# A change to a kernel

A Trainium2 kernel in raw Bass. Each change is traced through the code before it is run; then its result is given, and at the end why.

## The inputs

From the reference program:

~~~python
kernel_name = 'mk_decoder_postln_d2_seqx_r4_91c077'
~~~

The reference program's inputs, by name, type and shape:

~~~text
x: float32 [8, 256, 512]
ctx_2048: float32 [8, 256, 512]
mask_BxSxS2_ff0: float32 [8, 256, 256]
L0_attn_Wq: float32 [512, 2048]
L0_attn_Wk: float32 [512, 1024]
L0_attn_Wv: float32 [512, 1024]
L0_attn_Wg: float32 [512, 8]
L0_attn_Wc: float32 [2048, 512]
L0_attn_bc: float32 [512]
L0_ffn_w_router: float32 [512, 128]
L0_ffn_w_gate: float32 [512, 2048]
L0_ffn_w_up: float32 [512, 2048]
L0_ffn_w_down: float32 [256, 512]
L0_ffn_amplitudes: float32 [128, 8, 2]
L0_ffn_expert_scale: float32 [128]
L0_ffn_shared_w_gate: float32 [512, 512]
L0_ffn_shared_w_up: float32 [512, 512]
L0_ffn_shared_w_down: float32 [512, 512]
L1_attn_Wq: float32 [512, 512]
L1_attn_Wk: float32 [128, 512]
L1_attn_Wv: float32 [128, 512]
L1_attn_memory: float32 [128, 128]
L1_attn_memory_norm: float32 [128, 1]
L1_attn_memory_weight: float32 [1]
L1_xattn_wq: float32 [512, 512]
L1_xattn_bq: float32 [512]
L1_xattn_wk: float32 [512, 512]
L1_xattn_bk: float32 [512]
L1_xattn_wv: float32 [512, 512]
L1_xattn_bv: float32 [512]
L1_xattn_wo: float32 [512, 512]
L1_xattn_bo: float32 [512]
L1_ffn_router_w: float32 [8, 512]
L1_ffn_down_w: float32 [8, 16, 512]
L1_ffn_up_w: float32 [8, 512, 16]
~~~

## The kernel

This version passes the check below. Parts that the changes do not touch are left out, as marked.

~~~python
from contextlib import ExitStack
import numpy as np
import concourse.bass as bass
from concourse import mybir
F32 = mybir.dt.float32
F32R = mybir.dt.float32r
BF16 = mybir.dt.bfloat16
I32 = mybir.dt.int32
ALU = mybir.AluOpType
ACTF = mybir.ActivationFunctionType
AX = mybir.AxisListType
NT = 16
NP = 4
KC = 4
MAGIC = 12582912.0
NEG = -1.0e30
class Queue:
    def __init__(self, sem):
        self.sem, self.n, self.ops, self.seen, self.last = sem, 0, [], {}, None
    def wait(self, *tokens):
        for t in tokens:
            if t is None:
                continue
            sem, value = t
            if self.seen.get(sem.name, 0) < value:
                self.seen[sem.name] = value
                self.ops.append(["wait", (sem, value), {}, None])
    def put(self, name, *a, **k):
        self.ops.append([name, a, k, None])
        self.last = self.ops[-1]
    def mark(self):
        if self.last is None:
            return None
        if self.last[3] is None:
            self.n += 1
            self.last[3] = (self.sem, 1, self.n)
        return (self.sem, self.last[3][2])
    def step(self):
        t = self.mark()
        self.wait(t)
        return t
    def replay(self, calls, eng):
        for name, a, k, inc in self.ops:
            if name == "wait":
                eng.wait_ge(a[0], a[1])
                continue
            i = calls[name](*a, **k)
            if inc is not None:
                i.then_inc(inc[0], inc[1])
class Banks:
    def __init__(self, pe):
        self.pe, self.busy, self.free, self.age, self.clock = pe, [False] * 8, [()] * 8, list(range(-8, 0)), 0
    def take(self, n=1):
        starts = [b for b in range(0, 8, n) if not any(self.busy[b:b + n])]
        b = min(starts, key=lambda s: (n == 1 and not self.busy[s ^ 1], max(self.age[s:s + n])))
        for i in range(b, b + n):
            self.busy[i] = True
            self.pe.wait(*self.free[i])
        return b
    def give(self, b, n, *tokens):
        self.clock += 1
        for i in range(b, b + n):
            self.busy[i], self.free[i], self.age[i] = False, tokens, self.clock
def decoder(nc, d, out):
    ctx = ExitStack()
    with ctx:
        sems = [0]
        def sem(name):
            return ctx.enter_context(nc.semaphore(name))
        PE, ACT, DVE, POOL, SP = (Queue(sem(n)) for n in ("s_pe", "s_act", "s_dve", "s_pool", "s_sp"))
        QS = (PE, ACT, DVE, POOL)
        PS = ctx.enter_context(nc.psum_tensor("PS", [128, 8, 512], F32))
        banks = Banks(PE)
        def load(dst, src, after=()):
            SP.wait(*after)
            sems[0] += 1
            s = sem(f"s_d{sems[0]}")
            SP.put("dma", dst, src)
            SP.last[3] = (s, 16, 16)
            return (s, 16)
        def tensor(stack, name, shape, dt=F32):
            return stack.enter_context(nc.sbuf_tensor(name, shape, dt))
        def fence():
            marks = [q.mark() for q in QS]
            for q in (*QS, SP):
                q.wait(*[m for m in marks if m is not None and not (q is not SP and m[0].name == q.sem.name)])
            return marks
        xN = tensor(ctx, "xN", [128, NT, 512])
        soB = tensor(ctx, "soB", [128, 512])
        sw = tensor(ctx, "sw", [128, 4])
        so = tensor(ctx, "so", [128, 4])
        idF = tensor(ctx, "idF", [128, 128])
        onesF = tensor(ctx, "onesF", [128, 128])
        idB = tensor(ctx, "idB", [128, 128], BF16)
        onesel = tensor(ctx, "onesel", [128, 4, 32])
        st = tensor(ctx, "st", [128, 4, 6])
        mv = tensor(ctx, "mv", [128, 4, 2])
        nv = tensor(ctx, "nv", [128, 4])
        ny = tensor(ctx, "ny", [128, 4])
        na = tensor(ctx, "na", [128, 4])
        nb = tensor(ctx, "nb", [128, 4])
        tx = [None] * NT
        POOL.put("memset", idF[:, :], 0.0)
        POOL.put("memset", onesF[:, :], 1.0)
        POOL.put("memset", onesel[:, :, :], 0.0)
        POOL.step()
        POOL.put("affine_select", out=idF[:, :], in_=idF[:, :], compare_op=ALU.not_equal, fill=1.0,
# ... lines 108 to 112 left out
        t_const = POOL.mark()
        def split(dh, dl, src, *after, lo=None):
            ACT.wait(*after)
            ACT.put("activation", dh, src, ACTF.Copy)
            th = ACT.mark()
            q = lo or DVE
            q.wait(th, *after)
            q.put("tensor_tensor", dl, src, dh.bitcast(F32), ALU.subtract)
            return th, q.mark()
        def mm3(o, s, m, first, last, pick_s, pick_m):
            sh, sl = s
            mh, ml = m
            for i, (a, b) in enumerate(((sh, mh), (sh, ml), (sl, mh))):
                PE.put("matmul", o, pick_s(a), pick_m(b), start=first and i == 0, stop=last and i == 2)
        def norm_parts(tiles):
            n = len(tiles)
            def stats():
                for i, t in enumerate(tiles):
                    DVE.wait(tx[t])
                    DVE.put("bn_stats", st[:, i, :], xN[:, t, :])
                DVE.step()
                for i, t in enumerate(tiles):
                    DVE.put("bn_aggr", mv[:, i, :], st[:, i, :])
                DVE.step()
                DVE.put("tensor_scalar", nv[:, 0:n], mv[:, 0:n, 1], 1e-5, None, ALU.add)
                DVE.step()
            def seed():
                DVE.put("tensor_scalar", ny[:, 0:n].bitcast(I32), nv[:, 0:n].bitcast(I32), -0.5, float(0x5f3759df),
                        ALU.mult, ALU.add)
                DVE.step()
                newton(2)
            def newton(times):
                for _ in range(times):
                    DVE.put("tensor_tensor", na[:, 0:n], ny[:, 0:n], ny[:, 0:n], ALU.mult)
                    DVE.step()
                    DVE.put("scalar_tensor_tensor", out=nb[:, 0:n], in0=na[:, 0:n], scalar=-0.5, in1=nv[:, 0:n],
                            op0=ALU.mult, op1=ALU.mult)
                    DVE.step()
                    DVE.put("scalar_tensor_tensor", out=ny[:, 0:n], in0=nb[:, 0:n], scalar=1.5, in1=ny[:, 0:n],
                            op0=ALU.add, op1=ALU.mult)
                    DVE.step()
            def apply(q):
                q.wait(DVE.mark())
                for i, t in enumerate(tiles):
                    q.put("tensor_scalar", xN[:, t, :], xN[:, t, :], mv[:, i, 0:1], ny[:, i:i + 1],
                          ALU.subtract, ALU.mult)
                    tx[t] = q.mark()
                return tx[t]
            return stats, seed, lambda: newton(2), apply
        def norm(tiles, *after):
            DVE.wait(*after)
            a, b, c, e = norm_parts(tiles)
            a()
            b()
            c()
            e(DVE)
        def norm_fins(pairs_of):
            parts, last = {}, [None]
            def first(j):
                tiles = pairs_of(j)
                if tiles:
                    parts[j] = norm_parts(tiles)
                    DVE.wait(last[0])
                    parts[j][0]()
            def then(i):
                def f(j):
                    if j in parts:
                        parts[j][i]()
                return f
            def end(j):
                if j in parts:
                    last[0] = parts[j][3](POOL)
            return first, then(1), then(2), end
        def add_to_x(t, src, *after):
            DVE.wait(tx[t], *after)
            DVE.put("tensor_tensor", xN[:, t, :], src, xN[:, t, :], ALU.add)
            tx[t] = DVE.mark()
            return tx[t]
        def turn(tiles, kc):
            b = banks.take()
            PE.wait(t_const)
            for i, t in enumerate(tiles):
                PE.wait(tx[t])
                PE.put("transpose", PS[:, b, i * 128:(i + 1) * 128], xN[:, t, kc * 128:(kc + 1) * 128], idF[:, :])
            return b, PE.mark()
        def turn_split(p, tX, XH, XL):
            toks = []
            for kc in range(KC):
                b, t = turn(range(4 * p, 4 * p + 4), kc)
                c = slice(512 * p, 512 * p + 512)
                th, tl = split(XH[:, kc, c], XL[:, kc, c], PS[:, b, :], t)
                banks.give(b, 1, tl)
                toks += [th, tl]
            tX[p] = toks
        def drive(J, prep, s1, rows, st, pv, pv_at, fins, pv_lag=2, lead=15):
            acts = {}
            def at(slot, order, f, *a):
                acts.setdefault(slot, []).append((order, len(acts), f, a))
            for j in range(J):
                base = 8 * j
                for i, f in enumerate(prep(j)):
                    at(base - lead + i, 6 + i, f)
                for u, o in enumerate((0, 0, 1, 2, 2, 3, 4, 4)):
                    at(base - 8 + o, 0 if u in (0, 2, 3, 5, 6) else 2, s1, j, u)
                at(base - 3, 4, rows, j)
                for u in range(8):
                    at(base + u, 1, st, j, u)
                for g, u in enumerate(pv_at):
                    at(base + u + pv_lag, 3, pv, j, g)
                for lag, f in fins:
# ... lines 223 to 226 left out
        keyed, row_room = {}, []
        def sends(key, pairs, *after):
            SP.wait(*after)
            if key not in keyed:
                keyed[key] = [sem("s_k%d" % len(keyed)), 0]
            k = keyed[key]
            for dst, src in pairs:
                SP.put("dma", dst, src)
                k[1] += 16
                SP.last[3] = (k[0], 16, k[1])
            return (k[0], k[1])
        def add_pool(t, cols, src, *after):
            POOL.wait(tx[t], *after)
            POOL.put("tensor_tensor", xN[:, t, cols], src, xN[:, t, cols], ALU.add)
            tx[t] = POOL.mark()
            return tx[t]
        def turn_batch(j, XH, XL, done, *after):
            s = {}
            def high():
                b = s["b"] = banks.take(2)
                PE.wait(t_const, tx[2 * j], tx[2 * j + 1])
                for k in range(4):
                    for i in (0, 1):
                        PE.put("transpose", PS[:, b + k // 2, 256 * (k % 2) + 128 * i:256 * (k % 2) + 128 * i + 128],
                               xN[:, 2 * j + i, k * 128:k * 128 + 128], idF[:, :])
                s["v"] = PS[:, b:b + 2, :].rearrange("p k (a n) -> p (k a) n", a=2)
                ACT.wait(PE.mark(), *after)
                ACT.put("activation", XH[:, :, :], s["v"], ACTF.Copy)
                s["t"] = ACT.mark()
            def low():
                DVE.wait(s["t"], *after)
                DVE.put("tensor_tensor", XL[:, :, :], s["v"], XH[:, :, :].bitcast(F32), ALU.subtract)
                t = DVE.mark()
                banks.give(s["b"], 2, t)
                done(s["t"], t)
            return high, low
        def stack_q(key, z, QH, QL, *after):
            return sends(key, [(z[32 * r:32 * r + 32, :, :].rearrange("r (m i) t -> r i m t", i=4)[:, i, :, :].bitcast(F32),
                                s[32 * i:32 * i + 32, :, :].bitcast(F32))
                               for r, s in enumerate((QH, QH, QL)) for i in range(4)], *after)
        def maxima(key, M, mh, ml, z, t, *after):
# ... lines 268 to 274 left out
            th = ACT.mark()
            DVE.wait(th, *after)
            DVE.put("scalar_tensor_tensor", out=ml[:, :], in0=PS[0:16, b, 0:256], scalar=-1.0, in1=mh[:, :].bitcast(F32),
                    op0=ALU.mult, op1=ALU.subtract)
            tl = DVE.mark()
            banks.give(b, 1, tl)
            r = nc.dram_tensor("rows%d" % len(row_room), (2, 16, 256), F32, kind="Internal").ap()
# ... lines 282 to 284 left out
        def finish32(bd, dT, *after):
            ACT.wait(PE.mark(), *after)
            ACT.put("activation", dT[:, :], PS[:, bd, 0:256], ACTF.Copy)
            banks.give(bd, 1, ACT.mark())
            return ACT.mark()
# ... lines 290 to 309 left out
        with ExitStack() as ph:
            W = lambda name, shape, dt=F32: tensor(ph, name, shape, dt)
            XH, XL = W("aXH", [128, KC, 2048], F32R), W("aXL", [128, KC, 2048], F32R)
            gQK, gV, gC = W("gQK", [128, KC, 384]), W("gV", [128, KC, 256]), W("gC", [128, 2, 512])
            QKH, QKL = W("QKH", [128, KC, 384], F32R), W("QKL", [128, KC, 384], F32R)
            VH, VL = W("VH", [128, KC, 256], F32R), W("VL", [128, KC, 256], F32R)
            CH, CL = W("CH", [128, 2, 512], F32R), W("CL", [128, 2, 512], F32R)
            V = W("V", [128, NT, 2, 130])
            qk = W("qk", [128, 3, 512])
            A = W("A", [128, 2, 3, 128])
            E = W("E", [128, 2, 384])
# ... lines 321 to 326 left out
            MSK, UT, DM = W("MSK", [128, 128]), W("UT", [128, 256]), W("DM", [128, 2, 128])
# ... lines 328 to 345 left out
            def residual(p):
                t = load(xN[:, 4 * p:4 * p + 4, :], d["x"][:, 4 * p:4 * p + 4, :])
                for i in range(4 * p, 4 * p + 4):
                    POOL.wait(t, t_bc)
                    POOL.put("tensor_tensor", xN[:, i, :], xN[:, i, :], bc[:, :], ALU.add)
                    tx[i] = POOL.mark()
# ... lines 352 to 399 left out
            def weights_qk(t, *after):
                ACT.wait(*after)
                POOL.wait(*after)
                t_w["qk"] = split(QKH[:, :, :], QKL[:, :, :], gQK[:, :, :], t, lo=POOL)
            def weights_v(t, *after):
                ACT.wait(*after)
                POOL.wait(*after)
                t_w["v"] = split(VH[:, :, :], VL[:, :, :], gV[:, :, :], t, lo=POOL)
            def weights_c(t, *after):
                ACT.wait(*after)
                POOL.wait(*after)
                t_w["c"] = split(CH[:, :, :], CL[:, :, :], gC[:, :, :], t, lo=POOL)
# ... lines 412 to 414 left out
            S = {"qkb": None, "B": None, "E": None, "C": [None, None], "D": None, "Er": None, "yN": [None, None],
# ... lines 416 to 418 left out
            SC = 128.0 ** -0.5
# ... lines 420 to 569 left out
            N = len(steps)
# ... lines 571 to 598 left out
        with ExitStack() as ph:
            W = lambda name, shape, dt=F32: tensor(ph, name, shape, dt)
            QH, QL = W("cQH", [128, KC, 256], F32R), W("cQL", [128, KC, 256], F32R)
            qs = [W(f"cqs{i}", [98, 16, 256], F32R) for i in range(3)]
            ks = [W(f"cks{i}", [98, 16, 256], F32R) for i in range(3)]
            kr = [W(f"ckr{i}", [96, 8, 256]) for i in range(2)]
            V = [W(f"cV{i}", [128, 2, 512]) for i in range(3)]
            PT = [W(f"cPT{i}", [128, 2, 384]) for i in range(6)]
            nT, dT = W("cnT", [128, 4, 256]), W("cdT", [128, 256])
            M = [W(f"cM{i}", [128, 2, 16]) for i in range(2)]
# ... lines 609 to 612 left out
            NG, NGT = W("NG", [128, 128], BF16), W("NGT", [128, 256], BF16)
# ... lines 614 to 628 left out
            T = {}
            tkr = [(), ()]
            def prep(j):
                z = j % 3
                def loads():
                    T["V", j] = sends(("cV", z), [(V[z][:, :, :], d["c"][:, 2 * j:2 * j + 2, :])], T.get(("pv", j - 3)))
                    for c in (0, 1):
                        T["kr", c] = sends(("ckr", c), [(kr[c][32 * r:32 * r + 32, :, :],
                                                        d["cS"][:, 8 * c:8 * c + 8, 256 * j:256 * j + 256])
                                                       for r in range(3)], *tkr[c])
                def stack(*toks):
                    T["q", j] = stack_q(("cq", z), qs[z], QH, QL, *toks, T.get(("st", j - 3)))
                def turned(i):
                    if i == 0:
                        T["tb"] = turn_batch(j, QH, QL, stack, T.get(("q", j - 1)))
                    T["tb"][i]()
                def ones():
                    POOL.put("memset", ks[z][96:98, :, :].bitcast(F32), 1.0)
                    T["on", z] = POOL.step()
                def keys(c):
                    h = slice(8 * c, 8 * c + 8)
                    ACT.wait(T["kr", c], T.get(("st", j - 3)))
                    ACT.put("activation", ks[z][0:96, h, :], kr[c][:, :, :], ACTF.Copy)
                    th = ACT.mark()
                    POOL.wait(th, T["kr", c], POOL.mark())
                    POOL.put("tensor_tensor", ks[z][32:64, h, :], kr[c][32:64, :, :], ks[z][32:64, h, :].bitcast(F32),
                             ALU.subtract)
                    tl = POOL.step()
                    tkr[c] = (th, tl)
                    T["k", j, c] = (th, tl)
                return [loads, lambda: turned(0), lambda: turned(1), lambda: keys(0), lambda: keys(1)] + ([ones] if j < 3 else [])
            def s1(j, u):
                z = j % 3
                b = banks.take(2)
                PE.wait(T["q", j], *T["k", j, u // 4], t_ng)
                for a in (0, 1):
                    h = 2 * u + a
                    for q in (0, 1):
                        PE.put("matmul", PS[:, b + a, 256 * q:256 * q + 256], qs[z][0:96, h, 128 * q:128 * q + 128],
                               ks[z][0:96, h, :], start=True, stop=True, skip_group_check=True)
                        PE.put("matmul", PS[:, b + a, 384 * q:384 * q + 128], idB[:, :], NG[:, :],
                               start=False, stop=True, skip_group_check=True)
# ... lines 671 to 675 left out
            def rows(j):
                T["m", j], T["r", j] = maxima(("cr", 0), M[j % 2], mh, ml, qs[j % 3], T["s", j], T.get(("r", j - 1)),
                                              T.get(("st", j - 3)))
            def stt(j, u):
# ... lines 680 to 682 left out
                for a in (0, 1):
                    h = 2 * u + a
                    PE.put("matmul", PS[:, b + a, 0:256], ks[z][0:98, h, 128:256], qs[z][0:98, h, :],
                           start=True, stop=True, skip_group_check=True)
                    PE.put("matmul", PS[:, b + a, 256:512], ks[z][0:98, h, 0:128], qs[z][0:98, h, :],
                           start=False, stop=True, skip_group_check=True)
                    PE.put("matmul", PS[:, b + a, 128:384], idB[:, :], NGT[:, :],
# ... lines 690 to 693 left out
                ACT.wait(t, T.get(("pt", n - 6)))
                ACT.put("activation", PT[n % 6][:, :, :], PS[:, b:b + 2, 128:512], ACTF.Exp, scale=SC2)
                T["e", n] = ACT.mark()
                banks.give(b, 2, T["e", n])
# ... lines 698 to 718 left out
            def den(j):
                T["d", j] = finish32(T["den"], dT, T.get(("f", j - 1)))
            def fin(j):
                T["f", j] = quotient32(nT, dT, rc, oN, T["n", j], T["d", j], T.get(("x", j - 1)))
                for q in (0, 1):
                    T["x", j] = add_pool(2 * j + q, slice(0, 512), oN[:, q, :, :].rearrange("p h c -> p (h c)"), DVE.mark())
# ... lines 725 to 727 left out
        with ExitStack() as ph:
            W = lambda name, shape, dt=F32: tensor(ph, name, shape, dt)
            XH, XL = W("bXH", [128, KC, 2048], F32R), W("bXL", [128, KC, 2048], F32R)
            sg = [W(f"sg{i}", [128, KC, 512]) for i in range(2)]
            WH = [W(f"WH{i}", [128, KC, 512], F32R) for i in range(2)]
            WL = [W(f"WL{i}", [128, KC, 512], F32R) for i in range(2)]
# ... lines 734 to 737 left out
            DH, DL = W("DH", [128, 6, 512], F32R), W("DL", [128, 6, 512], F32R)
# ... lines 739 to 769 left out
            def route(p):
                nonlocal tlT
                b = banks.take()
                PE.wait(*tr, *tX[p])
                for kc in range(KC):
                    mm3(PS[:, b, :], (rH, rL), (XH, XL), kc == 0, kc == KC - 1,
                        lambda a: a[:, kc, :], lambda a: a[:, kc, 512 * p:512 * p + 512])
                ACT.wait(PE.mark(), tlT)
                ACT.put("activation", lT[:, :, :], PS[:, b, :].rearrange("p (a c) -> p a c", a=4), ACTF.Copy)
                t = ACT.mark()
                banks.give(b, 1, t)
                return t
# ... lines 782 to 851 left out
            def fetch(k):
                name, i = names[k]
                src = d[name] if i is None else d[name][i]
                tl_[k] = load(sg[k % 2][:, :, :], src, after=tw[k - 2] if k >= 2 else tr)
            def split_w(k):
                ACT.wait(tdone[k - 2] if k >= 2 else t_router if k else None)
                POOL.wait(tdone[k - 2] if k >= 2 else t_router if k else None)
                tw[k] = split(WH[k % 2][:, :, :], WL[k % 2][:, :, :], sg[k % 2][:, :, :], tl_[k], lo=POOL)
            n = 0
            def tile(k, t):
                nonlocal n
                b = banks.take()
                PE.wait(*tw[k], *tX[t // 4])
                for kc in range(KC):
                    mm3(PS[:, b, :], (XH, XL), (WH[k % 2], WL[k % 2]), kc == 0, kc == KC - 1,
# ... lines 867 to 889 left out
            def scale_first(p):
                for t in range(4 * p, 4 * p + 4):
                    DVE.wait(DVE.mark())
                    DVE.put("tensor_scalar", mixed[:, t, :], mixed[:, t, :], cf[:, t, 0:1], None, ALU.mult)
                    tmx[t] = DVE.mark()
# ... lines 895 to 936 left out
            def down(t, toks):
                nonlocal tT
                b = banks.take()
                PE.wait(*toks, *td_)
                for c in range(6):
                    mm3(PS[:, b, :], (tH, tL), (DH, DL), c == 0, c == 5, lambda a: a[:, c, :], lambda a: a[:, c, :])
                tT = PE.mark()
                banks.give(b, 1, add_to_x(t, PS[:, b, :], tT))
                if t % 4 == 3:
                    norm(range(t - 3, t + 1))
            hs = {}
            def shared_in(t):
                b = banks.take(2)
                for a_, k in ((0, 8), (1, 9)):
                    PE.wait(*tw[k])
                    for kc in range(KC):
                        mm3(PS[:, b + a_, :], (XH, XL), (WH[k % 2], WL[k % 2]), kc == 0, kc == KC - 1,
# ... lines 954 to 964 left out
            def turned(t):
                z = t % 2
                b = banks.take(2)
                PE.wait(hs[t], tmx[t])
                for c in range(2):
                    PE.put("transpose", PS[:, b, 128 * c:128 * c + 128], mixed[:, t, 128 * c:128 * c + 128], idF[:, :])
                for c in range(4):
                    PE.put("transpose", PS[:, b + 1, 128 * c:128 * c + 128], s2[z][:, 128 * c:128 * c + 128], idF[:, :])
                tm = PE.mark()
                ts2[z] = tm
                ACT.wait(tT)
                DVE.wait(tT)
                toks = [*split(tH[:, 0:2, :], tL[:, 0:2, :], PS[:, b, 0:256].rearrange("p (a c) -> p a c", a=2), tm)]
                toks += split(tH[:, 2:6, :], tL[:, 2:6, :], PS[:, b + 1, :].rearrange("p (a c) -> p a c", a=4), tm)
                banks.give(b, 2, *toks)
                return toks
# ... lines 981 to 988 left out
        with ExitStack() as ph:
            W = lambda name, shape, dt=F32: tensor(ph, name, shape, dt)
            WH, WL = W("aWH", [128, KC, 768], F32R), W("aWL", [128, KC, 768], F32R)
            PT = W("aPT", [128, 6, 2, 512])
            wst = PT[:, :, :, :].rearrange("p a b c -> p (a b c)")[:, 0:3072].rearrange("p (k n) -> p k n", k=4)
            XH = [W(f"aXH{i}", [128, KC, 256], F32R) for i in range(2)]
            XL = [W(f"aXL{i}", [128, KC, 256], F32R) for i in range(2)]
            QH, QL = W("aQH", [128, 2, 256], F32R), W("aQL", [128, 2, 256], F32R)
            KH, KL = W("aKH", [128, 256], F32R), W("aKL", [128, 256], F32R)
            qr, e1, sgm = W("aqr", [128, 2, 256]), W("ae1", [128, 2, 256]), W("sgm", [128, 2, 256])
            vT = W("avT", [128, 256])
            qs = [W(f"aqs{i}", [98, 8, 2, 256], F32R) for i in range(3)]
            ks = [W(f"aks{i}", [98, 8, 256], F32R) for i in range(2)]
            V = [W(f"aV{i}", [128, 2, 8, 32]) for i in range(2)]
            nT = W("anT", [128, 2, 512])
            M = [W(f"aM{i}", [128, 2, 16]) for i in range(2)]
            mh, ml = W("amh", [16, 256], F32R), W("aml", [16, 256], F32R)
            oN, am = W("aoN", [128, 2, 2, 8, 16]), W("aam", [128, 2, 2, 128])
            rc, rc2 = W("arc", [128, 2, 16, 1]), W("arc2", [128, 2, 16, 1])
            rm, rm2 = W("arm", [128, 2, 2, 1]), W("arm2", [128, 2, 2, 1])
            mem = W("mem", [128, 130])
            mw, w1, w0 = W("amw", [128, 1]), W("aw1", [128, 1]), W("aw0", [128, 1])
            zq = nc.dram_tensor("zq", (16, 2, 128, 2, 256), F32, kind="Internal").ap()
            zk = nc.dram_tensor("zk", (8, 2, 128, 256), F32, kind="Internal").ap()
            t1 = load(wst[:, :, :], d["aw"])
            t2 = load(mem[:, 0:128], d["mem"])
            t3 = load(mem[:, 128:129], d["memn"])
            t4 = load(mw[:, :], d["memw"].rearrange("(a n) -> a n", a=1).broadcast_to([128, 1]))
            t_on = {}
            for z, q in enumerate((DVE, POOL)):
                q.put("memset", ks[z][0:96, :, :].bitcast(F32), 0.0)
                q.step()
                q.put("memset", ks[z][96:98, :, :].bitcast(F32), 1.0)
                q.step()
                q.put("memset", V[z][:, :, :, 16:32], 0.0)
                q.step()
                q.put("memset", V[z][:, :, :, 16:17], 1.0)
                t_on["k", z] = t_on["v", z] = q.step()
                q.put("memset", qs[z][0:96, :, :, :].bitcast(F32), 0.0)
                t_on["q", z] = q.step()
            POOL.put("memset", qs[2][0:96, :, :, :].bitcast(F32), 0.0)
            t_on["q", 2] = POOL.step()
            ACT.wait(t4)
            ACT.put("activation", w1[:, :], mw[:, :], ACTF.Exp, scale=-1.0)
            DVE.wait(ACT.mark())
            DVE.put("tensor_scalar", w1[:, :], w1[:, :], 1.0, None, ALU.add)
            DVE.step()
            DVE.put("reciprocal", w1[:, :], w1[:, :])
            DVE.step()
            DVE.put("tensor_scalar", w0[:, :], w1[:, :], -1.0, 1.0, ALU.mult, ALU.add)
            DVE.step()
            tw = split(WH[:, :, :], WL[:, :, :], wst[:, :, :], t1)
            T = {("pt", -1): tw[1]}
            def prep(j):
                bt, mp, z, y = j // 2, j % 2, j % 3, (j // 2) % 2
                def turned(i):
                    if i == 0:
                        T["tb"] = turn_batch(bt, XH[y], XL[y], lambda *t: T.update({("X", bt): t}), T.get(("xu", bt - 2)))
                    T["tb"][i]()
                def project(ms, b):
                    PE.wait(*tw, *T["X", bt])
                    for i, m in enumerate(ms):
                        for kc in range(KC):
                            mm3(PS[:, b, 256 * i:256 * i + 256], (WH, WL), (XH[y], XL[y]), kc == 0, kc == KC - 1,
                                lambda a: a[:, kc, 128 * m:128 * m + 128], lambda a: a[:, kc, :])
                    T["xu", bt] = PE.mark()
                    return T["xu", bt]
                def keys():
                    b = banks.take()
                    t = project((4, 5), b)
                    ACT.wait(t, T.get(("kr", bt - 1)))
                    DVE.wait(t, T.get(("kr", bt - 1)))
                    th, tl = split(KH[:, :], KL[:, :], PS[:, b, 0:256], t)
                    DVE.wait(T.get("vt"))
                    DVE.put("tensor_copy", vT[:, :], PS[:, b, 256:512])
                    T["vT"] = DVE.mark()
                    banks.give(b, 1, T["vT"])
                    t = sends(("aw", 2), [(zk[bt, i], s[:, :].bitcast(F32)) for i, s in enumerate((KH, KL))], th, tl)
                    T["kr", bt] = sends(("ak", y), [(ks[y][16 * r:16 * r + 16, :, :].bitcast(F32),
                                                    zk[bt, i].rearrange("(h r) t -> r h t", r=16))
                                                   for r, i in enumerate((0, 1, 0))],
                                        t, T.get(("st", 2 * bt - 3)), t_on["k", y])
                def values():
                    b = banks.take()
                    PE.wait(T["vT"])
                    for i in (0, 1):
                        PE.put("transpose", PS[:, b, 128 * i:128 * i + 128], vT[:, 128 * i:128 * i + 128], idF[:, :])
                    T["vt"] = PE.mark()
                    ACT.wait(T["vt"], t_on["v", y], T.get(("pv", 2 * bt - 3)))
                    ACT.put("activation", V[y][:, :, :, 0:16],
                            PS[:, b, 0:256].rearrange("p (t h c) -> p t h c", t=2, h=8), ACTF.Copy)
                    T["V", bt] = ACT.mark()
                    banks.give(b, 1, T["V", bt])
                def queries():
# ... lines 1083 to 1088 left out
                    tr = ACT.mark()
                    th, tl = split(QH[:, :, :], QL[:, :, :], src, t)
                    banks.give(b, 1, tl)
                    t = sends(("aw", 0), [(zq[j, i], s[:, :, :].bitcast(F32)) for i, s in enumerate((QH, QL))], th, tl)
# ... lines 1093 to 1099 left out
                def elu():
                    ACT.wait(T["e1"])
                    ACT.put("activation", e1[:, :, :], e1[:, :, :], ACTF.Exp)
                    POOL.wait(ACT.mark(), POOL.mark())
                    POOL.put("tensor_tensor", sgm[:, :, :], e1[:, :, :], qr[:, :, :], ALU.add)
                    T["sg", j] = POOL.mark()
# ... lines 1106 to 1130 left out
            def s1(j, u):
                z, y = j % 3, (j // 2) % 2
                b = banks.take(2)
                PE.wait(T["q", j], T["kr", j // 2])
                for a in (0, 1):
                    for q in (0, 1):
# ... lines 1137 to 1143 left out
            def rows(j):
                T["m", j], T["r", j] = maxima(("ar", 0), M[j % 2], mh, ml,
                                              qs[j % 3][:, :, :, :].rearrange("p h a t -> p (h a) t"), T["s", j],
                                              T.get(("r", j - 1)), T.get(("st", j - 3)))
            def stt(j, u):
# ... lines 1149 to 1156 left out
                n = 8 * j + u
                ACT.wait(t, T.get(("pt", n - 6)), tw[1])
                ACT.put("activation", PT[:, n % 6, :, :], PS[:, b:b + 2, :], ACTF.Exp, scale=0.25)
                T["e", n] = ACT.mark()
# ... lines 1161 to 1203 left out
        with ExitStack() as both:
# ... lines 1205 to 1210 left out
            zkH = nc.dram_tensor("zkH", (32, 16, 2048), F32, kind="Internal").ap()
            zkL = nc.dram_tensor("zkL", (32, 16, 2048), F32, kind="Internal").ap()
            zv = nc.dram_tensor("zv", (128, 16, 512), F32, kind="Internal").ap()
            INV = float(np.float32(1.0 / np.sqrt(32)))
            tqb, tqt = [None] * 4, [None]
            T = {}
# ... lines 1217 to 1245 left out
            with ExitStack() as ph:
                W = lambda name, shape, dt=F32: tensor(ph, name, shape, dt)
                wst = [W(f"xst{i}", [128, KC, 512]) for i in range(2)]
                wq = [W(f"xwq{i}", [128, KC, 512]) for i in range(2)]
                WKH, WKL = W("WKH", [128, KC, 512], F32R), W("WKL", [128, KC, 512], F32R)
                WVH, WVL = W("WVH", [128, KC, 512], F32R), W("WVL", [128, KC, 512], F32R)
                XH = [W(f"xXH{i}", [128, KC, 512], F32R) for i in range(2)]
                XL = [W(f"xXL{i}", [128, KC, 512], F32R) for i in range(2)]
                KH, KL = W("xKH", [128, 4, 512], F32R), W("xKL", [128, 4, 512], F32R)
# ... lines 1255 to 1265 left out
                def context(p):
                    z = p % 2
                    t = load(wst[z][:, :, :], d["cT"][:, :, 512 * p:512 * p + 512], after=free[z])
                    ACT.wait(T.get(("xu", p - 2)))
                    DVE.wait(T.get(("xu", p - 2)))
                    T["X", p] = free[z] = split(XH[z][:, :, :], XL[z][:, :, :], wst[z][:, :, :], t)
# ... lines 1272 to 1278 left out
                def weight(i):
                    w_, s_ = ((qw, sw), (ow, so))[i // 4]
                    o = i % 4
                    t_qw.append((quantise(0, wq[i // 4][:, o, :], s_[:, o:o + 1], tq_[i // 4]),
                                 w_[:, :, 128 * o:128 * o + 128]))
                n = 0
                for p in range(NP):
                    z = p % 2
                    for m in range(4):
# ... lines 1288 to 1294 left out
                        th = ACT.mark()
                        DVE.wait(th, T.get(("z", p - 1)))
                        DVE.put("scalar_tensor_tensor", out=KL[:, m, :], in0=PS[:, b, :], scalar=bk[:, m:m + 1],
                                in1=KH[:, m, :].bitcast(F32), op0=ALU.add, op1=ALU.subtract)
# ... lines 1299 to 1338 left out
            with ExitStack() as ph:
                W = lambda name, shape, dt=F32: tensor(ph, name, shape, dt)
                QH, QL = W("xQH", [128, KC, 256], F32R), W("xQL", [128, KC, 256], F32R)
                qs = [W(f"xqs{i}", [98, 16, 256], F32R) for i in range(3)]
                ks = [W(f"xks{i}", [98, 16, 256], F32R) for i in range(3)]
                V = [W(f"xV{i}", [128, 2, 512]) for i in range(2)]
                PT = [W(f"xPT{i}", [128, 2, 512]) for i in range(3)]
                nT, dT = W("xnT", [128, 4, 256]), W("xdT", [128, 256])
                M = [W(f"xM{i}", [128, 2, 16]) for i in range(2)]
# ... lines 1348 to 1364 left out
                def prep(j):
                    z, y, c = j % 3, j % 2, slice(256 * j, 256 * j + 256)
                    def loads():
                        p = j // 2
                        T["k", j] = sends(("xk", z), [(ks[z][32 * r:32 * r + 32, :, :].bitcast(F32), s[:, :, c])
                                                      for r, s in enumerate((zkH, zkL, zkH))], T.get(("st", j - 3)))
                        if j == 0:
                            T["mr", 0] = sends(("xmr", 0), [(mr[:, :, :], d["maskT"][:, 0:2, :])])
                        T["mk", j] = sends(("xmk", y), [(mk[y][:, :, :], d["mask"][:, 2 * j:2 * j + 2, :])],
                                           T.get(("s", j - 2)))
                    def q_in(i):
                        T["qi", i] = quantise(i, xN[:, 2 * j + i, :], sx[:, i:i + 1], tx[2 * j + i], T.get(("dq", j - 1)))
# ... lines 1377 to 1408 left out
                    def q_out_():
                        v = QL[:, :, :].bitcast(F32)
                        ACT.wait(T["dq", j], t_bqs, T.get(("q", j - 1)))
                        for m in range(4):
                            ACT.put("activation", v[:, m, :], v[:, m, :], ACTF.Identity, bias=bqs[:, m:m + 1], scale=INV)
                        ACT.step()
                        ACT.put("activation", QH[:, :, :], v, ACTF.Copy)
                        th = ACT.mark()
                        POOL.wait(th)
                        POOL.put("tensor_tensor", QL[:, :, :], v, QH[:, :, :].bitcast(F32), ALU.subtract)
                        T["q", j] = stack_q(("xq", z), qs[z], QH, QL, th, POOL.mark(), T.get(("st", j - 3)))
                    def masks():
                        T["V", j] = sends(("xV", y), [(V[y][:, :, :], zv[:, 2 * j:2 * j + 2, :])], T.get(("pv", j - 2)))
                        ACT.wait(T.get(("st", j - 2)))
                        POOL.wait(T.get(("st", j - 2)), T["mr", j])
                        T["mT", j] = split(mH[y][:, :, :], mL[y][:, :, :], mr[:, :, :], T["mr", j], lo=POOL)
                        if j < 7:
                            T["mr", j + 1] = sends(("xmr", 0), [(mr[:, :, :], d["maskT"][:, 2 * j + 2:2 * j + 4, :])],
                                                   *T["mT", j])
# ... lines 1428 to 1446 left out
                def rows(j):
                    T["m", j], T["r", j] = maxima(("xr", 0), M[j % 2], mh, ml, qs[j % 3], T["s", j],
                                                  T.get(("r", j - 1)), T.get(("st", j - 3)))
                    masks_of[j]()
# ... lines 1451 to 1496 left out
                def den(j):
                    T["d", j] = finish32(T["den"], dT, T.get(("f", j - 1)))
                def fin(j):
                    T["f", j] = quotient32(nT, dT, rc, oN, T["n", j], T["d", j], T.get(("oq", 0)), T.get(("oq", 1)))
                    T["o", j] = DVE.mark()
                def flat(i):
                    return oN[:, i, :, :].rearrange("p h c -> p (h c)")
                def q_o(j):
                    for i in (0, 1):
                        T["oq", i] = quantise(2 + i, flat(i), sy[:, i:i + 1], T["o", j], T.get(("y", i)))
                def t_o(j):
                    for i in (0, 1):
                        T["oT", i] = spread(2 + i, oT[:, i, :, :], T["oq", i], T.get("ou"))
# ... lines 1510 to 1534 left out
        with ExitStack() as ph:
            W = lambda name, shape, dt=F32: tensor(ph, name, shape, dt)
            XH, XL = W("fXH", [128, KC, 2048], F32R), W("fXL", [128, KC, 2048], F32R)
            wst, ust = W("fst", [128, KC, 136]), W("ust", [128, 512])
            WH, WL = W("fWH", [128, KC, 136], F32R), W("fWL", [128, KC, 136], F32R)
            UH, UL = W("UH", [128, 512], F32R), W("UL", [128, 512], F32R)
# ... lines 1541 to 1564 left out
            def turned_logits(p):
                PE.wait(tl8[p])
                for i in range(4):
                    PE.put("transpose", PS[:, bl, 32 * p + 8 * i:32 * p + 8 * i + 8], lT[p % 2][:, 128 * i:128 * i + 128],
                           idF[0:8, 0:8])
                tlT[p % 2] = PE.mark()
            turn_split(0, tX, XH, XL)
            for p in range(NP):
# ... lines 1573 to 1575 left out
                b = banks.take()
                PE.wait(*tw, *tX[p])
                for kc in range(KC):
                    mm3(PS[0:8, b, :], (WH, WL), (XH, XL), kc == 0, kc == KC - 1,
# ... lines 1580 to 1621 left out
            def gates(p):
                b = banks.take()
                PE.wait(t_gate)
                for i in range(4):
                    PE.put("transpose", PS[0:8, b, 128 * i:128 * i + 128], gt[:, 4 * p + i, :], idF[:, :])
                q = ACT
                q.wait(PE.mark())
                q.put("activation", gT[:, p, :], PS[0:8, b, :], ACTF.Copy)
                tgT[p] = q.mark()
                banks.give(b, 1, tgT[p])
            def weighted(p):
                z = p % 2
                b = banks.take()
                PE.wait(tgT[p], t_r)
                PE.put("matmul", PS[:, b, :], R8[:, :], gT[:, p, :], start=True, stop=True)
                DVE.wait(PE.mark(), tha[p], ta_.get(p - 2))
                DVE.put("tensor_tensor", gB[z][:, :], ha[:, p, :], PS[:, b, :], ALU.mult)
                t = DVE.mark()
                banks.give(b, 1, t)
                ACT.wait(tfree[z])
                DVE.wait(tfree[z])
                th, tl = split(aH[z][:, :], aL[z][:, :], gB[z][:, :], t)
                ta_[p] = tl
                tG[p] = (th, tl)
            def outputs(p):
                z = p % 2
                for i in range(4):
                    b = banks.take()
                    PE.wait(*tG[p], *tu_)
                    mm3(PS[:, b, :], (aH[z], aL[z]), (UH, UL), True, True,
                        lambda a: a[:, 128 * i:128 * i + 128], lambda a: a[:, :])
                    banks.give(b, 1, add_to_x(4 * p + i, PS[:, b, :], PE.mark()))
                tfree[z] = PE.mark()
                norm(range(4 * p, 4 * p + 4))
                to.append(sends(("out", p), [(out[:, 4 * p:4 * p + 4, :], xN[:, 4 * p:4 * p + 4, :])], DVE.mark()))
            gates(0)
            gates(1)
            weighted(0)
            weighted(1)
            for p in range(NP):
                outputs(p)
                if p + 2 < NP:
                    gates(p + 2)
                    weighted(p + 2)
            SP.wait(*to)
        block = ctx.enter_context(nc.Block())
        @block.tensor
        def _(e):
            PE.replay({"matmul": e.matmul, "transpose": e.transpose}, e)
        @block.scalar
        def _(e):
            ACT.replay({"activation": e.activation}, e)
        @block.vector
        def _(e):
            DVE.replay({"tensor_tensor": e.tensor_tensor, "tensor_scalar": e.tensor_scalar, "tensor_copy": e.tensor_copy,
                        "scalar_tensor_tensor": e.scalar_tensor_tensor, "tensor_reduce": e.tensor_reduce,
                        "reciprocal": e.reciprocal, "memset": e.memset, "max": e.max, "match_replace": e.match_replace,
                        "bn_stats": e.bn_stats, "bn_aggr": e.bn_aggr,
                        "tensor_tensor_reduce": e.tensor_tensor_reduce}, e)
        @block.gpsimd
        def _(e):
            POOL.replay({"tensor_tensor": e.tensor_tensor, "tensor_scalar": e.tensor_scalar,
                         "tensor_copy": e.tensor_copy, "memset": e.memset, "affine_select": e.affine_select}, e)
        @block.sync
        def _(e):
            SP.replay({"dma": e.dma_start}, e)
def kernel(**inputs):
# ... lines 1689 to 1692 left out
    a = {k: _np.asarray(v) for k, v in inputs.items()}
    tiles = lambda m: m.reshape(-1, 128, m.shape[-1]).transpose(1, 0, 2)
    x, c = a["x"].reshape(2048, 512), a["ctx_2048"].reshape(2048, 512)
    wq, wk, wv, wc = (a["L0_attn_" + n] for n in ("Wq", "Wk", "Wv", "Wc"))
    lay = {
        "x": tiles(x), "xT": tiles(x.T), "c": tiles(c), "cT": tiles(c.T),
        "cS": c.T.reshape(16, 32, 2048).transpose(1, 0, 2),
        "mask": tiles(a["mask_BxSxS2_ff0"].reshape(2048, 256)),
        "maskT": tiles(a["mask_BxSxS2_ff0"].transpose(0, 2, 1).reshape(2048, 256)),
        "Wqk": _np.stack([tiles(_np.concatenate([wq[:, 256 * g:256 * g + 256], wk[:, 128 * g:128 * g + 128]], 1))
                          for g in range(8)]),
        "Wv": _np.stack([tiles(wv[:, 256 * g:256 * g + 256]) for g in range(4)]),
        "Wc": _np.stack([tiles(wc[256 * g:256 * g + 256, :]) for g in range(8)]),
        "Wg": tiles(a["L0_attn_Wg"]), "bc": a["L0_attn_bc"],
        "wr": tiles(a["L0_ffn_w_router"]),
# ... lines 1708 to 1723 left out
    for name, v in lay.items():
        v = _np.ascontiguousarray(v)
        arrays[f"in_{name}"] = v
        d[name] = nc.dram_tensor(f"in_{name}", v.shape, _mybir.dt.from_np(v.dtype), kind="ExternalInput").ap()
    out = nc.dram_tensor("out_0", (128, 16, 512), _mybir.dt.float32, kind="ExternalOutput").ap()
# ... lines 1729 to 1732 left out
~~~

## The check

Each version is built for the chip and then run in the instruction-level simulator with its race detector on. The run must end, and the outputs must be finite and agree with the reference within bounds. A version can fail by a data race, a semaphore race, a deadlock, NaN or inf, wrong values, a read of memory that it has not written, or a refusal by the build. The simulator fills memory that was never written with NaN and refuses most reads of bytes that still belong to an earlier tile.

## Change 1, to the kernel above

~~~diff
--- before.py
+++ after.py
@@ -92,6 +92,7 @@
         idF = tensor(ctx, "idF", [128, 128])
         onesF = tensor(ctx, "onesF", [128, 128])
         idB = tensor(ctx, "idB", [128, 128], BF16)
+        nc_ = tensor(ctx, "nc", [128, 4])
         onesel = tensor(ctx, "onesel", [128, 4, 32])
         st = tensor(ctx, "st", [128, 4, 6])
         mv = tensor(ctx, "mv", [128, 4, 2])
@@ -124,11 +125,12 @@
             mh, ml = m
             for i, (a, b) in enumerate(((sh, mh), (sh, ml), (sl, mh))):
                 PE.put("matmul", o, pick_s(a), pick_m(b), start=first and i == 0, stop=last and i == 2)
+        tn = [None]
         def norm_parts(tiles):
             n = len(tiles)
             def stats():
                 for i, t in enumerate(tiles):
-                    DVE.wait(tx[t])
+                    DVE.wait(tx[t], tn[0])
                     DVE.put("bn_stats", st[:, i, :], xN[:, t, :])
                 DVE.step()
                 for i, t in enumerate(tiles):
@@ -152,6 +154,17 @@
                             op0=ALU.add, op1=ALU.mult)
                     DVE.step()
             def apply(q):
+                if q is ACT:
+                    DVE.wait(tn[0])
+                    DVE.put("scalar_tensor_tensor", out=nc_[:, 0:n], in0=mv[:, 0:n, 0], scalar=-1.0, in1=ny[:, 0:n],
+                            op0=ALU.mult, op1=ALU.mult)
+                    DVE.step()
+                    q.wait(DVE.mark())
+                    for i, t in enumerate(tiles):
+                        q.put("activation", xN[:, t, :], xN[:, t, :], ACTF.Identity, bias=nc_[:, i:i + 1],
+                              scale=ny[:, i:i + 1])
+                        tn[0] = tx[t] = q.mark()
+                    return tn[0]
                 q.wait(DVE.mark())
                 for i, t in enumerate(tiles):
                     q.put("tensor_scalar", xN[:, t, :], xN[:, t, :], mv[:, i, 0:1], ny[:, i:i + 1],
@@ -165,7 +178,7 @@
             a()
             b()
             c()
-            e(DVE)
+            e(ACT)
         def norm_fins(pairs_of):
             parts, last = {}, [None]
             def first(j):
@@ -181,7 +194,7 @@
                 return f
             def end(j):
                 if j in parts:
-                    last[0] = parts[j][3](POOL)
+                    last[0] = parts[j][3](DVE)
             return first, then(1), then(2), end
         def add_to_x(t, src, *after):
             DVE.wait(tx[t], *after)
@@ -650,10 +663,11 @@
                     ACT.wait(T["kr", c], T.get(("st", j - 3)))
                     ACT.put("activation", ks[z][0:96, h, :], kr[c][:, :, :], ACTF.Copy)
                     th = ACT.mark()
-                    POOL.wait(th, T["kr", c], POOL.mark())
-                    POOL.put("tensor_tensor", ks[z][32:64, h, :], kr[c][32:64, :, :], ks[z][32:64, h, :].bitcast(F32),
+                    q = POOL if j else DVE
+                    q.wait(th, T["kr", c], POOL.mark())
+                    q.put("tensor_tensor", ks[z][32:64, h, :], kr[c][32:64, :, :], ks[z][32:64, h, :].bitcast(F32),
                              ALU.subtract)
-                    tl = POOL.step()
+                    tl = q.step()
                     tkr[c] = (th, tl)
                     T["k", j, c] = (th, tl)
                 return [loads, lambda: turned(0), lambda: turned(1), lambda: keys(0), lambda: keys(1)] + ([ones] if j < 3 else [])
@@ -1014,6 +1028,16 @@
             t2 = load(mem[:, 0:128], d["mem"])
             t3 = load(mem[:, 128:129], d["memn"])
             t4 = load(mw[:, :], d["memw"].rearrange("(a n) -> a n", a=1).broadcast_to([128, 1]))
+            ACT.wait(t4)
+            ACT.put("activation", w1[:, :], mw[:, :], ACTF.Exp, scale=-1.0)
+            DVE.wait(ACT.mark())
+            DVE.put("tensor_scalar", w1[:, :], w1[:, :], 1.0, None, ALU.add)
+            DVE.step()
+            DVE.put("reciprocal", w1[:, :], w1[:, :])
+            DVE.step()
+            DVE.put("tensor_scalar", w0[:, :], w1[:, :], -1.0, 1.0, ALU.mult, ALU.add)
+            DVE.step()
+            tw = split(WH[:, :, :], WL[:, :, :], wst[:, :, :], t1)
             t_on = {}
             for z, q in enumerate((DVE, POOL)):
                 q.put("memset", ks[z][0:96, :, :].bitcast(F32), 0.0)
@@ -1028,16 +1052,6 @@
                 t_on["q", z] = q.step()
             POOL.put("memset", qs[2][0:96, :, :, :].bitcast(F32), 0.0)
             t_on["q", 2] = POOL.step()
-            ACT.wait(t4)
-            ACT.put("activation", w1[:, :], mw[:, :], ACTF.Exp, scale=-1.0)
-            DVE.wait(ACT.mark())
-            DVE.put("tensor_scalar", w1[:, :], w1[:, :], 1.0, None, ALU.add)
-            DVE.step()
-            DVE.put("reciprocal", w1[:, :], w1[:, :])
-            DVE.step()
-            DVE.put("tensor_scalar", w0[:, :], w1[:, :], -1.0, 1.0, ALU.mult, ALU.add)
-            DVE.step()
-            tw = split(WH[:, :, :], WL[:, :, :], wst[:, :, :], t1)
             T = {("pt", -1): tw[1]}
             def prep(j):
                 bt, mp, z, y = j // 2, j % 2, j % 3, (j // 2) % 2
@@ -1653,7 +1667,7 @@
                     banks.give(b, 1, add_to_x(4 * p + i, PS[:, b, :], PE.mark()))
                 tfree[z] = PE.mark()
                 norm(range(4 * p, 4 * p + 4))
-                to.append(sends(("out", p), [(out[:, 4 * p:4 * p + 4, :], xN[:, 4 * p:4 * p + 4, :])], DVE.mark()))
+                to.append(sends(("out", p), [(out[:, 4 * p:4 * p + 4, :], xN[:, 4 * p:4 * p + 4, :])], tx[4 * p + 3]))
             gates(0)
             gates(1)
             weighted(0)
~~~

### Trace

1. The diff, in its order.
   - A new SBUF tensor `nc_`, named "nc", of shape [128, 4] fp32.
   - A shared cell `tn = [None]`; `stats` adds `tn[0]` to its DVE wait.
   - `apply` gets an ACT branch: one DVE op writes `nc_`, then ACT runs `activation` Identity in place on `xN`.
   - `norm` calls `e(ACT)` in place of `e(DVE)`.
   - `norm_fins` `end` applies on DVE in place of POOL.
   - In the `cks` prep, the subtraction into `ks[z][32:64]` runs on DVE for j = 0.
   - The w1/w0 chain and the `tw` split move ahead of the `ks`, `V` and `qs` memsets.
   - The output DMA waits `tx[4 * p + 3]` instead of `DVE.mark()`.

2. `nc_` takes 16 bytes per partition before any padding. The full SBUF total cannot be formed, since many allocations are left out, and the growth is small. The Python name `nc_` does not shadow `nc`. No printed tensor is named "nc".

3. The ACT branch, arithmetic and legality. DVE writes `nc_ = (mean * -1) * ny`, and ACT computes `ny * x + nc_`, which equals `(x - mean) * ny`. With n = 4, `mv[:, 0:n, 0]` is [128, 4] at step 2, and `ny` and `nc_` are [128, 4] at step 1, so the shapes agree. All three start at partition 0. `bias=nc_[:, i:i + 1]` and `scale=ny[:, i:i + 1]` are [128, 1] fp32 SBUF operands, the per-partition pointer form that the Trainium skill's ScalarE page gives for scale and bias. The result differs only by rounding, since the affine is a single fma.

4. Does anything read `nc_`, `ny` or `mv` before it is written? `newton` ends in `DVE.step()`, so `ny` is complete before the `nc_` op. `mv` was closed by the step after `bn_aggr`. After the `nc_` op, `DVE.step()` and `q.wait(DVE.mark())` make ACT wait for it. `mark()` reuses the same number when the last op is already marked. All inputs are written and ordered.

5. Can the next norm overwrite `ny` or `nc_` while ACT still reads them? Take `outputs(0)` then `outputs(1)`. The first leaves `tn[0]` at the ACT token of tile 3. The second's `stats` issues `DVE.wait(tx[t], tn[0])` before its first `bn_stats`, and `seed` and the new `nc_` write come later on that queue. The ACT semaphore rises in order, ScalarE's queue being strict FIFO, so tile 3's value covers tiles 0 to 2. The branch also waits on `tn[0]` just before writing `nc_`. The WAR on both small tensors is closed.

6. `xN` itself. ACT writes `xN[t]` after DVE's `bn_stats`, which waited for `tx[t]` from `add_to_x`; ACT's wait on the later DVE token brings that add along. Each tile then gets its own ACT token in `tx[t]`. Later users `turn`, `turn_batch`, `add_to_x`, `add_pool` and `q_in` all name `tx`, so they follow the new engine. `down` calls `norm` on tiles t-3..t; its next printed `xN` uses are the adds of other tiles. Hidden callers might have taken `DVE.mark()` for a finished norm; those lines are left out and prove nothing.

7. Output DMA. A retained `DVE.mark()` would have named the `nc_` op and missed ACT's writes. The new `tx[4 * p + 3]` is 3, 7, 11, 15 for p = 0..3, the last ACT apply of each group, and covers all four tiles. `SP.wait(*to)` still ends the run.

8. `norm_fins` on DVE. `end(j)` puts `DVE.wait(DVE.mark())` before two `tensor_scalar` ops where `pairs_of(j)` gives two tiles, each marked into `tx`. `first(j)` waits `last[0]`, now a DVE token, before the next statistics overwrite `st` and later `mv` and `ny`. VectorE does not make same-engine read-after-write safe, but here `newton`'s step and the explicit wait supply the semaphore. `xN` was last written by `add_pool` on POOL; `stats` waited that `tx`. If an ACT norm came earlier, `tn[0]` is awaited too. An ACT norm after a DVE apply is safe: its `bn_aggr` sits behind a step whose count follows the applies.

9. `keys(c)`, trip j = 0, z = 0, c = 0 and 1. DVE waits `th` (ACT's copy into `ks[0][0:96]`), the load token and the last POOL mark, then reads `kr[c][32:64]` and `ks[0][32:64]` and writes the latter. Both SBUF inputs start at partition 32, one quadrant, so the two-input hang condition on VectorE does not arise. `tl = q.step()` is a DVE token; `T["k", 0, c]` passes it to PE in `s1`, and `tkr[c]` passes it to SP before `kr[c]` is reloaded for j = 1. Trip j = 1 uses POOL on `ks[1]`. Trip j = 3 returns to `ks[0]`: ACT waits `("st", 0)`, which lies after PE's use of the DVE result, and POOL waits that ACT. Trip j = 7 is the same with z = 1.

10. Did POOL's old order protect the `ones` memset? It writes `ks[z][96:98]`, disjoint from 32:64, comes after `keys` in the prep list, and has its own token `T["on", z]`. Its wait would be in left-out lines of `stt`; the old key tokens for j = 0 were issued before that memset and never covered it.

11. The moved block. `split` reads `wst`, inside PT, after `t1`, and writes WH and WL. The memsets touch `ks`, `V` and `qs`, all separate. PT is first overwritten by ACT after `tw[1]`, which follows both reads of `wst`. `w1` is written by ACT after `t4`, and each DVE op of the chain is stepped.

12. What did the old position imply? `tw[1]` used to follow the DVE memsets of slot z = 0, so PE's `*tw` covered them by chance. That is gone. `keys` has `t_on["k", y]` before writing `ks[y]`, and that token is stepped after the ones rows and `V`. `values` has `t_on["v", y]` before `V[y]`, and PE reaches both through `T["kr", ...]` and `T["V", bt]`. For `qs[z]` the wait sits in left-out lines of `queries`; slots 1 and 2 are cleared on POOL, which `tw` never covered.

13. Deadlock? Every wait names a token of an op already put in the lists, so the emission order is itself a valid completion order. Moving the block keeps this, and `t1` to `t4` are loaded above it. Per-queue counts only rise, so `seen` drops only implied waits, and no semaphore gains a second incrementer.

14. Weighing. No printed line yields a fault. The riskiest new access is ACT's read of `ny` and `nc_` against the next norm's DVE writes, closed by `DVE.wait(tx[t], tn[0])`; the next is the output DMA, closed by `tx[4 * p + 3]`. The remainder is the hidden `qs` wait and hidden users of a norm's completion. The forecast is that the version passes.

Verdict before the run: it passes the check (chance of passing: 88 in 100).

### Result

The version passed the check.

## Why change 1 passed

A near version failed with a data race:

~~~text
RaceCondition: Single-core race (core 0)
WRITE(xN) without proper synchronization with prior op READ(xN) that updates s_k38 to 16, but this WRITE only waited on s_k38 >= 0. The prior op is SDMA packets on HWDGE queue of SP (qSPDynamicHW) engines 0,1,2,3,4,5,6,7,8,9,10,11,12,13,14,15 (#624 on engine 0).
Prior Instruction I-24607 :  SP DMACopy wait:S[s_dve]>=2054 out=[dt.float32@out_0_set:[[8192, 128], [1, 2048]]] in=[dt.float32@xN_set:[[8192, 128], [1, 2048]]] queue=qSPDynamicHW mode=Copy oob_is_err=True cce_op=AluOpType.bypass single_packet=False ant_dge_precooked=True  update:S[s_k38]+=16
[cut]
~~~

From that version to this one:

~~~diff
--- before.py
+++ after.py
@@ -1668,5 +1668,5 @@
                 tfree[z] = PE.mark()
                 norm(range(4 * p, 4 * p + 4))
-                to.append(sends(("out", p), [(out[:, 4 * p:4 * p + 4, :], xN[:, 4 * p:4 * p + 4, :])], DVE.mark()))
+                to.append(sends(("out", p), [(out[:, 4 * p:4 * p + 4, :], xN[:, 4 * p:4 * p + 4, :])], tx[4 * p + 3]))
             gates(0)
             gates(1)
~~~

The easiest place to break was the output store in `outputs`. `norm` now calls `e(ACT)`, so the last DVE op is the small write of `nc_`, while the final values of `xN` come from ACT's in-place `activation`.

The near version kept `DVE.mark()` there. Its store carries `wait:S[s_dve]>=2054` and no ACT wait, and reads 2048 fp32 per partition, which is four tiles of 512. `q.wait(DVE.mark())` in `apply` gates ACT on the same kind of DVE token, so store and normalisation could run together. The message reports a WRITE(xN) that waited only on `s_k38 >= 0` against that DMA read. The cut message does not name the writer; it is likely an ACT apply.

This version passes `tx[4 * p + 3]`. `tn[0] = tx[t] = q.mark()` makes it ACT's token for the group's last tile, and by the Trainium skill's ScalarE queue rule (strict FIFO) it also covers the three tiles before it. The read now follows all four writes. The deciding rule, that a DMA's read and another engine's overlapping write need an ordering semaphore, comes from the message; which token supplies it comes from the code. The small operands are kept by `DVE.wait(tx[t], tn[0])`.

The trace in hindsight. The forecast was right. Step 7 decided it: it predicted that a kept `DVE.mark()` would name the `nc_` op and miss ACT's writes, and the near version's run agrees. Step 8's "two `tensor_scalar` ops" rests on `pairs_of`, whose callers are left out. Steps 6, 10 and 12 left hidden users of a finished norm, the `T["on", z]` wait and the `qs` wait open; the pass settles these for the simulator's checks, and a chip run is not run. Step 5's closing of `ny` and `nc_` by `tn[0]` holds in the printed code, though no run shows the kernel without that wait.

To carry over. When the last write of a buffer moves to another engine, check every later reader, output DMAs included, for a token of the new engine; a mark of the old engine may name only the op that prepares the scalars.
